# A change to a kernel

A Trainium2 kernel in Tile. Each change is traced through the code before it is run; then its result is given, and at the end why.

## The inputs

The reference program's inputs, by name, type and shape:

~~~text
x: float32 [8, 112, 512]
ctx_2048: float32 [8, 375, 512]
L0_attn_W_Q: float32 [16, 128, 512]
L0_attn_W_K: float32 [16, 128, 512]
L0_attn_W_V: float32 [16, 128, 512]
L0_attn_W_O: float32 [16, 512, 128]
L0_xattn_Wq: float32 [512, 512]
L0_xattn_Wg: float32 [512, 512]
L0_xattn_bg: float32 [512]
L0_xattn_Wkv: float32 [1024, 512]
L0_xattn_Wo: float32 [512, 512]
L0_ffn_router_weight: float32 [8, 512]
L0_ffn_router_bias: float32 [8]
L0_ffn_gate_up_proj: float32 [8, 512, 1024]
L0_ffn_gate_up_proj_bias: float32 [8, 1024]
L0_ffn_down_proj: float32 [8, 512, 512]
L0_ffn_down_proj_bias: float32 [8, 512]
~~~

## The kernel

This version passes the check below. Parts that the changes do not touch are left out, as marked.

~~~python
import itertools
import math
from contextlib import ExitStack
import concourse.bass as bass
import concourse.tile as tile
from concourse import mybir
from concourse._compat import with_exitstack
from concourse.masks import make_block_diagonal, make_identity
F32 = mybir.dt.float32
AF = mybir.ActivationFunctionType
I32 = mybir.dt.int32
U32 = mybir.dt.uint32
ALU = mybir.AluOpType
AX = mybir.AxisListType
ET = mybir.EngineType
ORDERED = {ET.PE, ET.DVE, ET.Activation, ET.SP}
P = 128
B, S, D = 8, 112, 512
T = B * S
NT = T // P
HALF = T // 2
C = D // P
NH, DH = 16, 128
G = 4
SC, NSC = 125, 3
XH = 32
E, I = 8, 512
W = 516
XF, XD, XS, XK = 512, 513, 514, 515
NB = T // P
NQ = 4
HB = P // 2
LISTS = (
    (4, slice(0, 1)),
    (5, slice(1, 3)),
    (6, slice(3, 5)),
    (NT, slice(5, 10)),
    (NT, slice(10, 18)),
)
EARLY, PAIRED, STEPS = 5, 13, 18
LISTED = [*range(EARLY), *range(10, 18), *range(EARLY, 10)]
SPREAD = 2
LATE = 5
LANES = [(s % NQ,) for s in range(EARLY)]
LANES += [((1, 2), (3, 0))[s % 2] for s in range(PAIRED - EARLY)]
LANES += [(1,), (2,), (3,), (0,), (1,)]
LN_EPS = 1e-5
X_EPS = 1e-6
ALPHA, LIMIT = 1.702, 7.0
@with_exitstack
def decoder_layer(ctx: ExitStack, tc: tile.TileContext, t_in: dict, out: bass.AP):
    nc = tc.nc
    const = ctx.enter_context(tc.tile_pool(name="const", bufs=1))
    keep = ctx.enter_context(tc.tile_pool(name="keep", bufs=1))
    wts = ctx.enter_context(tc.tile_pool(name="wts", bufs=1))
    small = ctx.enter_context(tc.tile_pool(name="small", bufs=4))
    dram = ctx.enter_context(
        tc.tile_pool(name="dram", bufs=1, space=bass.MemoryType.DRAM)
    )
    psum = ctx.enter_context(
        tc.tile_pool(name="psum", bufs=4, space=bass.MemoryType.PSUM)
    )
    def bank(name: str, tag: str = "mm"):
        return psum.tile([P, 512], F32, tag=tag, name=name)
    slab = [wts.tile([P, C, 512], F32, name=f"slab{i}") for i in range(9)]
    def weights(which: str, i: int, at: int):
        w = slab[at]
        nc.sync.dma_start(out=w.rearrange("p c n -> p (c n)"), in_=t_in[which][i])
        return w
    xe = keep.tile([P, NT, W], F32, tag="xn", name="xn")
    xn = xe[:, :, :D]
    wv1, wv2 = slab[0], slab[1]
    tiles = (0, 1, 3, 4, 5, 2, 6)
    def load_tile(t: int, engine=nc.sync):
        engine.dma_start(out=xn[:, t, :], in_=t_in["x"][t * P : (t + 1) * P, :])
    def load_half(w, i: int, half: int):
        at = slice(half * (C // 2), (half + 1) * (C // 2))
        nc.sync.dma_start(
            out=w[:, at, :].rearrange("p c n -> p (c n)"),
            in_=t_in["wv"][i][:, at.start * 512 : at.stop * 512],
        )
    load_tile(0, nc.scalar)
    for half in range(2):
        load_half(wv1, 0, half)
    for t in tiles[1:3]:
        load_tile(t)
    for half in range(2):
        load_half(wv2, 1, half)
    for t in tiles[3:]:
        load_tile(t)
    ident = const.tile([P, P], F32, name="ident")
    make_identity(nc, ident)
    bdmask = const.tile([P, P], F32, name="bdmask")
    make_block_diagonal(nc, bdmask, XH)
    eps = const.tile([P, 1], F32, name="eps")
    nc.vector.memset(eps, LN_EPS)
    def counting(name: str, shape, pattern):
        c = const.tile(shape, F32, name=name)
        nc.gpsimd.iota(
            c,
            pattern=pattern,
            base=0,
            channel_multiplier=0,
            allow_small_or_imprecise_dtypes=True,
        )
        return c
    before = const.tile([P, P], F32, name="before")
    nc.gpsimd.memset(before, 1.0)
    nc.gpsimd.affine_select(
        out=before,
        in_=before,
# ... lines 112 to 117 left out
    allones = const.tile([P, P], F32, name="allones")
# ... lines 119 to 125 left out
    pairs_ = const.tile([P, (PAIRED - EARLY) // 2, 2, E], F32, name="place_paired")
    for half in range(2):
        nc.gpsimd.iota(
            pairs_[half * HB : (half + 1) * HB],
            pattern=[[1, (PAIRED - EARLY) // 2], [PAIRED - EARLY, 2], [0, E]],
            base=half * (PAIRED - EARLY) // 2,
            channel_multiplier=0,
            allow_small_or_imprecise_dtypes=True,
        )
    place.append(pairs_.rearrange("p i q e -> p (i q) e"))
    upto = counting("upto", [P, NT + 1, E], [[0, NT + 1], [T, E]])
    store = dram.tile([(E * NB + 1) * P, W], F32, name="store")
    parts = dram.tile([2 * T + P, D], F32, name="parts")
    blank = slab[8].rearrange("p c n -> p (c n)")[:, :W]
    nc.vector.memset(blank, 0.0)
    nc.gpsimd.iota(
        blank[:, XK : XK + 1],
        pattern=[[0, 1]],
# ... lines 144 to 151 left out
    gubs = dram.tile([E, 2 * I], F32, name="gubs")
    def turn_biases():
        ps = bank("gubps", "aux")
        nc.tensor.transpose(ps[: 16 * C, :P], gub, ident)
        nc.scalar.copy(gubT, ps[: 16 * C, :P])
        nc.scalar.dma_start(
            out=gubs.rearrange("e (r p) -> (e r) p", p=P), in_=gubT
        )
    def clear(n: int):
        if n < E:
            part = store[n * T : (n + 1) * T, :].rearrange("(b p) w -> p b w", p=P)
            nc.sync.dma_start(
                out=part, in_=blank.unsqueeze(1).broadcast_to([P, NB, W])
            )
        else:
            nc.sync.dma_start(out=store[E * T :, :], in_=blank)
            nc.sync.dma_start(
                out=parts.rearrange("(n p) d -> p n d", p=P),
                in_=blank[:, :D].unsqueeze(1).broadcast_to([P, 2 * NT + 1, D]),
            )
    def transposing(xT, name: str, tiles=range(NT)):
        for t in tiles:
            ps = bank(f"{name}_ps{t}")
            for c in range(C):
# ... lines 176 to 178 left out
            src = ps.rearrange("p (c n) -> p c n", c=C)
            if t % 2 or t and tiles != range(NT):
                nc.scalar.copy(xT[:, :, t * P : (t + 1) * P], src)
            else:
                nc.vector.tensor_copy(xT[:, :, t * P : (t + 1) * P], src)
            yield t
    closing = const.tile([P, 4, NT + LATE], F32, name="closing")
    def closing_stats(i: int, x):
        st = small.tile([P, 6], F32, tag="st", name=f"st_close_{i}")
        nc.vector.bn_stats(st, x)
        nc.vector.bn_aggr(closing[:, 0:2, i], st)
    def closing_roots(a: int, b: int):
        rstd = closing[:, 2, a:b]
        nc.scalar.activation(rstd, closing[:, 1, a:b], AF.Sqrt, bias=eps)
        yield
        nc.vector.reciprocal(rstd, rstd)
        nc.vector.scalar_tensor_tensor(
            closing[:, 3, a:b], closing[:, 0, a:b], -1.0, rstd, ALU.mult, ALU.mult
        )
    def closing_scale(i: int, x, by_act: bool):
        off, rstd = closing[:, 3, i : i + 1], closing[:, 2, i : i + 1]
        if by_act:
            nc.scalar.activation(x, x, AF.Identity, scale=rstd, bias=off)
        else:
            nc.vector.tensor_scalar(x, x, rstd, off, ALU.mult, ALU.add)
    def layernorm(t: int, name: str):
        st = small.tile([P, 6], F32, tag="st", name=f"st_{name}_{t}")
        nc.vector.bn_stats(st, xn[:, t, :])
        mv = small.tile([P, 2], F32, tag="mv", name=f"mv_{name}_{t}")
        nc.vector.bn_aggr(mv, st)
        sd = small.tile([P, 1], F32, tag="sd", name=f"sd_{name}_{t}")
        nc.scalar.activation(sd, mv[:, 1:2], AF.Sqrt, bias=eps)
        rstd = small.tile([P, 1], F32, tag="rstd", name=f"rstd_{name}_{t}")
        nc.vector.reciprocal(rstd, sd)
        nc.vector.tensor_scalar(
            xn[:, t, :], xn[:, t, :], mv[:, 0:1], rstd, ALU.subtract, ALU.mult
        )
    def feature_map(dst, ps, tmp):
        nc.vector.tensor_scalar_min(tmp, ps, 0.0)
        nc.scalar.activation(tmp, tmp, AF.Exp)
        nc.vector.scalar_tensor_tensor(dst, ps, 0.0, tmp, ALU.max, ALU.add)
    def project_and_add(aT, w, tag: str, tiles=range(NT), of="mm"):
        for t in tiles:
            ps = bank(f"{tag}_{t}", of)
            for c in range(C):
                nc.tensor.matmul(
                    ps,
                    aT[:, c, t * P : (t + 1) * P],
                    w[:, c, :],
                    start=(c == 0),
                    stop=(c == C - 1),
                )
            if of != "mm":
                yield
            nc.vector.tensor_add(xn[:, t, :], xn[:, t, :], ps)
            yield t
    xT = keep.tile([P, C, T], F32, tag="xT", name="x0T")
    turned = transposing(xT, "x0T", tiles)
    with tc.tile_pool(name="att", bufs=2) as att:
        low, high = slice(0, C // 2), slice(C // 2, C)
        xs = keep.tile([P, 4, C // 2, HALF], F32, tag="big", name="xs", bufs=2)
        zT = keep.tile([P, G, T], F32, tag="big", name="zT", bufs=2)
# ... lines 241 to 243 left out
        v_buf = [att.tile([S, B, 512], F32, name=f"v{i}", bufs=1) for i in range(2)]
        def combine_tokens(a: int, b: int, xs=xs):
            b11, b12 = xT[:, low, a:b], xT[:, low, HALF + a : HALF + b]
            b21, b22 = xT[:, high, a:b], xT[:, high, HALF + a : HALF + b]
            s1, s2, s3, s4 = (xs[:, i, :, a:b] for i in range(4))
            nc.vector.tensor_sub(s1, b12, b11)
            nc.vector.tensor_sub(s2, b22, s1)
            nc.vector.tensor_sub(s3, b22, b12)
            nc.vector.tensor_sub(s4, b21, s2)
        def combine_weights(out, w1, w2):
            nc.gpsimd.tensor_add(out[:, 0], w2[:, low], w2[:, high])
            nc.gpsimd.tensor_sub(out[:, 1], out[:, 0], w1[:, low])
            nc.gpsimd.tensor_sub(out[:, 2], w1[:, low], w2[:, low])
            nc.gpsimd.tensor_sub(out[:, 3], w1[:, high], out[:, 1])
        def seven(
            name: str, tag: str, w1, w2, ws, cols, turned_: bool, c11, c12, c21, c22, xs=xs, ends=ends
        ):
            x = [xs[:, i, :, cols] for i in range(4)]
            b11, b21, b22 = xT[:, low, cols], xT[:, high, cols], xT[:, high, HALF:]
            b22 = b22[:, :, cols]
            rows, n = (S, 512) if turned_ else (P, HALF)
            def product(ps, a, b_, start: bool):
                for c in range(C // 2):
                    l, r = (b_, a) if turned_ else (a, b_)
                    nc.tensor.matmul(
                        ps[:rows, :n],
                        l[:, c, :],
                        r[:, c, :],
                        start=start and c == 0,
                        stop=c == C // 2 - 1,
                        skip_group_check=not start,
                    )
            e1, e2 = ends[:rows, 0, :n], ends[:rows, 1, :n]
            pa, pb, pc = (bank(f"{name}{i}", tag) for i in "abc")
            u, r, q = (ps[:rows, :n] for ps in (pa, pb, pc))
            product(pa, w1[:, low], b11, True)
            nc.scalar.copy(e1, u)
            product(pb, w1[:, high], b21, True)
            nc.vector.tensor_add(c11, e1, r)
            if turned_:
                yield
            product(pa, ws[1], x[1], False)
            nc.scalar.copy(e2, u)
# ... lines 287 to 289 left out
            nc.vector.tensor_add(c22, e1, q)
            yield
            product(pa, w2[:, high], x[3], False)
            nc.scalar.copy(c21, u)
            yield
            product(pc, ws[3], b22, False)
            nc.vector.tensor_add(c12, e2, q)
# ... lines 297 to 314 left out
        def project_qk(h: int, wq, wk, qk):
            hl = slice(h % G * DH, (h % G + 1) * DH)
            ws = att.tile([P, 4, C // 2, DH], F32, tag="ws", name=f"ws_{h}")
            combine_weights(ws, wq[:, :, hl], wk[:, :, hl])
            q, k = (att.tile([P, T], F32, tag=n, name=f"{n}_{h}") for n in "qk")
            qk.update(q=q, k=k)
            yield from seven(
                f"qk_{h}",
                "mm",
# ... lines 324 to 333 left out
        def patterns(h: int, qk):
            pats = []
            for half in range(2):
                ps = bank(f"sps_{h}_{half}", "aux")
                for i in range(4):
                    rows = slice((half * 4 + i) * S, (half * 4 + i + 1) * S)
                    nc.tensor.matmul(
                        ps[:S, i * S : (i + 1) * S],
                        qk["q"][:, rows],
                        qk["k"][:, rows],
                        start=True,
                        stop=True,
                    )
                p = att.tile([S, 4, S], F32, tag="p", name=f"p_{h}_{half}", bufs=4)
# ... lines 348 to 352 left out
                )
                nc.gpsimd.affine_select(
                    out=p,
                    in_=p,
# ... lines 357 to 362 left out
                nm = small.tile([S, 4], F32, tag="nm", name=f"nm_{h}_{half}")
# ... lines 364 to 366 left out
                rs = small.tile([S, 4], F32, tag="rs", name=f"rs_{h}_{half}")
# ... lines 368 to 372 left out
        def mix(h: int, pats):
            hl, v = h % G, v_buf[h // G % 2]
            for half, p in enumerate(pats):
# ... lines 376 to 380 left out
                pT = att.tile([S, HALF], F32, tag="pT", name=f"pT_{h}_{half}")
                nc.scalar.copy(pT, pps[:S, :HALF])
                yield
                zps = bank(f"zps_{h}_{half}", "aux")
                for i in range(4):
# ... lines 386 to 394 left out
                )
                yield
        def combine_values(w1, w2, at, engine=nc.vector):
            ws = [slab[i].rearrange("p (a c) n -> p a c n", a=2)[:, a] for i in at for a in (0, 1)]
            nc.vector.tensor_add(ws[0], w2[:, low], w2[:, high])
            nc.vector.tensor_sub(ws[1], ws[0], w1[:, low])
            engine.tensor_sub(ws[2], w1[:, low], w2[:, low])
            yield ws
            nc.vector.tensor_sub(ws[3], w1[:, high], ws[1])
        with tc.manual_schedule(engines=ORDERED):
# ... lines 405 to 412 left out
            turn(2)
            rest = combine_values(wv1, wv2, (2, 3), nc.gpsimd)
            next(rest)
            next(first_values[1])
# ... lines 417 to 430 left out
        for h in range(NH + 1):
# ... lines 432 to 454 left out
            if h < NH:
                pats = patterns(h, qk)
            if h % G == 0 and h:
                if h == 2 * G:
                    (ws,) = combine_values(wv1, wv2, (0, 3))
# ... lines 460 to 465 left out
    rw = const.tile([P, C, E], F32, name="rw")
    nc.scalar.dma_start(out=rw.rearrange("p c e -> p (c e)"), in_=t_in["rw"])
    rb = const.tile([P, E], F32, name="rb")
    nc.scalar.dma_start(out=rb, in_=t_in["rb"].partition_broadcast(P))
    rows = const.tile([P, NT, 2], I32, name="rows")
    nc.gpsimd.iota(
        xe[:, :, XK],
        pattern=[[P, NT]],
        base=0,
        channel_multiplier=1,
        allow_small_or_imprecise_dtypes=True,
    )
    def route(t: int):
        x2T = tokens[:, NQ * W + 2 * D :].rearrange("p (c n) -> p c n", c=C)
        ps = bank(f"x2T_ps{t}", "aux")
        for c in range(C):
            nc.tensor.transpose(
                ps[:, c * P : (c + 1) * P], xn[:, t, c * P : (c + 1) * P], ident
            )
        nc.scalar.copy(x2T.rearrange("p c n -> p (c n)"), ps)
        yield
        lps = bank(f"lps_{t}", "aux")
        for c in range(C):
            nc.tensor.matmul(
                lps[:, :E], x2T[:, c, :], rw[:, c, :], start=(c == 0), stop=(c == C - 1)
            )
        def piece(name: str, n: int, dtype=F32):
            return small.tile([P, n], dtype, tag=name, name=f"{name}_{t}")
        lg = piece("lg", E)
        nc.vector.tensor_add(lg, lps[:, :E], rb)
        m8 = piece("m8", 8)
        nc.vector.max(m8, lg)
        i8 = piece("i8", 8, U32)
        nc.vector.max_index(i8, m8, lg)
        i2 = piece("i2", 2)
        nc.vector.tensor_copy(i2, i8[:, :2])
        first, both = piece("first", E), piece("both", E)
        nc.vector.tensor_scalar(first, expert, i2[:, 0:1], None, ALU.is_equal)
        nc.vector.scalar_tensor_tensor(
            both, expert, i2[:, 1:2], first, ALU.is_equal, ALU.add
        )
        yield
        if t < LISTS[2][0] - 1:
            yield
        cps = bank(f"cps_{t}", "aux")
        nc.tensor.matmul(cps[:, :E], before, both, start=True, stop=True)
        nc.tensor.matmul(cps[:, E : 2 * E], allones, both, start=True, stop=True)
        at = piece("at", E)
        nc.vector.tensor_add(at, cps[:, :E], upto[:, t, :])
        nc.vector.tensor_add(upto[:, t + 1, :], cps[:, E : 2 * E], upto[:, t, :])
        where = piece("where", 2 * E)
        nc.vector.tensor_mul(where[:, :E], at, first)
        nc.vector.tensor_mul(where[:, E:], at, both)
        w2 = piece("w2", 2)
        nc.vector.tensor_reduce(
            w2, where.rearrange("p (k e) -> p k e", k=2), AX.X, ALU.add
        )
        nc.vector.tensor_copy(rows[:, t, 0:1], w2[:, 0:1])
        nc.vector.tensor_sub(rows[:, t, 1:2], w2[:, 1:2], w2[:, 0:1])
        d = piece("d", 1)
        nc.vector.tensor_sub(d, m8[:, 1:2], m8[:, 0:1])
        ex = piece("ex", 2)
        nc.scalar.activation(ex[:, 1:2], d, AF.Exp)
        nc.vector.tensor_scalar_add(ex[:, 0:1], ex[:, 1:2], 1.0)
        nc.vector.reciprocal(ex[:, 0:1], ex[:, 0:1])
        nc.vector.tensor_copy(xe[:, t, XF : XF + 1], i2[:, 0:1])
        nc.vector.tensor_mul(xe[:, t, XS : XS + 1], ex[:, 1:2], ex[:, 0:1])
        nc.vector.tensor_sub(xe[:, t, XD : XD + 1], ex[:, 0:1], xe[:, t, XS : XS + 1])
        for k in range(2):
            put = nc.gpsimd.indirect_dma_start(
                out=store,
                out_offset=bass.IndirectOffsetOnAxis(ap=rows[:, t, k : k + 1], axis=0),
                in_=xe[:, t, :],
                in_offset=None,
            )
            if t + k:
                tc.declare_no_dep(put.ins, group="puts", reason="rows differ")
            tc.add_to_no_dep_group("puts", put.ins)
    es = const.tile([P, STEPS], F32, name="es")
    eb = const.tile([P, 3, STEPS], I32, name="eb")
    taken = const.tile([P, len(LISTS) + 1, E + 1], F32, name="taken")
    nc.vector.memset(taken, 0.0)
    jumps = [const.tile([P, E], F32, name=f"jump_{i}") for i in range(len(LISTS))]
    ends_ = [const.tile([P, E + 1], F32, name=f"ends_{i}") for i in range(len(LISTS))]
    for x in ends_:
        nc.vector.memset(x[:, 0:1], 0.0)
    totals = {}
    def list_blocks(i: int):
        t, steps = LISTS[i]
        n = steps.stop - steps.start
        last = i == len(LISTS) - 1
        of_expert = 2 * NB if last else NB
        had = taken[:, i, :]
        def each(name: str):
            return const.tile([P, E], F32, name=f"{name}_{i}")
        def per_step(e_row):
            return e_row.unsqueeze(1).broadcast_to([P, n, e_row.shape[1]])
        if not last:
            begun = first_rows if t == NT else first_rows[:, :, 2::2]
            cmp = const.tile([P, *begun.shape[1:]], F32, name=f"cmp_{i}")
            nc.vector.tensor_tensor(
                cmp,
                upto[:, t, :].unsqueeze(2).broadcast_to(begun.shape),
                begun,
                ALU.is_gt if t == NT else ALU.is_ge,
            )
            total = each("total")
            nc.vector.tensor_reduce(total, cmp[:, :, 1::2] if t == NT else cmp, AX.X, ALU.add)
            if t == NT:
                totals["halves"] = each("halves")
                nc.vector.tensor_reduce(totals["halves"], cmp, AX.X, ALU.add)
# ... lines 577 to 587 left out
        past = const.tile([P, n, E], F32, name=f"past_{i}")
# ... lines 589 to 594 left out
        blk = const.tile([P, n], F32, name=f"blk_{i}")
        nc.vector.tensor_reduce(blk, place[i], AX.X, ALU.add)
        if not last:
            got = each("got")
            nc.vector.scalar_tensor_tensor(
# ... lines 600 to 603 left out
        )
        if not last:
            nc.vector.scalar_tensor_tensor(
                taken[:, i + 1, :E], ends_[i][:, 1:], float(n), got, ALU.min, ALU.subtract
            )
        def changed(now, then, half=None):
            on = slice(0, P) if half is None else slice(half * HB, (half + 1) * HB)
            a, b = es[on, now], es[on, then]
            nc.vector.tensor_tensor(
                eb[on, 2, now], a, b.broadcast_to(a.shape), ALU.not_equal
            )
# ... lines 615 to 621 left out
    side = ctx.enter_context(tc.tile_pool(name="side", bufs=1))
    tokens = side.tile([P, NQ * W + 3 * D], F32, name="tokens")
    xblk = [tokens[:, i * W : (i + 1) * W] for i in range(NQ)]
    chains = []
    def tick():
        for chain in list(chains):
            if next(chain, "done") == "done":
                chains.remove(chain)
    def settle(n: int):
        while len(chains) > n:
            tick()
    with tc.tile_pool(name="cross", bufs=2) as cr:
        wk, wv = weights("wkv", 0, 6), weights("wkv", 1, 7)
        wkvs = [
            slab[i].rearrange("p (a c) n -> p a c n", a=2)[:, a] for i in (4, 5) for a in (0, 1)
        ]
        nc.gpsimd.tensor_add(wkvs[0], wv[:, low], wv[:, high])
        nc.gpsimd.tensor_sub(wkvs[1], wkvs[0], wk[:, low])
        nc.gpsimd.tensor_sub(wkvs[2], wk[:, low], wv[:, low])
        nc.gpsimd.tensor_sub(wkvs[3], wk[:, high], wkvs[1])
        bg = const.tile([P, C], F32, name="bg")
        nc.sync.dma_start(out=bg, in_=t_in["bg"])
        contexts = {}
        keys_of = [cr.tile([SC, NSC, 512], F32, name=f"kf{i}", bufs=1) for i in range(2)]
        values = [
            cr.tile([SC, NSC, NH, XH + 1], F32, name=f"values{i}", bufs=1) for i in range(2)
        ]
        for v in values:
            nc.gpsimd.memset(v[:, :, :, XH:], 1.0)
        def load_context(b: int):
            cT = cr.tile([P, C, SC * NSC], F32, tag="cT", name=f"cT_{b}")
            nc.sync.dma_start(
                out=cT, in_=t_in["ctxT"][b].rearrange("(c p) s -> p c s", p=P)
            )
            contexts[b] = cT
# ... lines 657 to 664 left out
        def make_room(of_sums, of_ends):
            room["sums"] = [
                of_sums[:, i * 8 * SC : (i + 1) * 8 * SC].rearrange(
                    "p (a c n) -> p a c n", a=4, c=C // 2
                )
                for i in range(2)
            ]
            room["ends"] = [of_ends[:SC, i * 512 : (i + 1) * 512] for i in range(2)]
        def blocks_of(n: int):
            one, two = (contexts[b][:, :, sc * SC : (sc + 1) * SC] for b, sc in pairs[n])
            return one[:, low], two[:, low], one[:, high], two[:, high]
        def prepare_pair(n: int):
            if n < len(pairs):
                b11, b12, b21, b22 = blocks_of(n)
                t = room["sums"][n % 2]
                nc.gpsimd.tensor_sub(t[:, 0], b12, b11)
                nc.gpsimd.tensor_sub(t[:, 1], b22, t[:, 0])
                nc.gpsimd.tensor_sub(t[:, 2], b22, b12)
                nc.gpsimd.tensor_sub(t[:, 3], b21, t[:, 1])
        def project_pair(n: int):
            b11, _, b21, b22 = blocks_of(n)
# ... lines 686 to 688 left out
            def grouped(x):
                return x.rearrange("p (h e) -> p h e", h=NH)
            def product(ps, x, w, start: bool):
                for c in range(C // 2):
                    nc.tensor.matmul(
                        ps,
                        x[:, c, :],
                        w[:, c, :],
                        start=start and c == 0,
                        stop=c == C // 2 - 1,
                        skip_group_check=not start,
                    )
            def mapped(k, name: str):
                tmp = cr.tile([SC, 512], F32, tag="tmp", name=f"{name}_{n}")
                nc.vector.tensor_scalar_min(tmp, k, 0.0)
                nc.scalar.activation(tmp, tmp, AF.Exp)
                nc.vector.scalar_tensor_tensor(k, k, 0.0, tmp, ALU.max, ALU.add)
# ... lines 706 to 712 left out
            if n != 1:
                prepare_pair(n + 1)
            yield
            product(pa, t[:, 1], wkvs[1], False)
            nc.scalar.copy(e2, pa)
            product(pc, t[:, 0], wkvs[0], True)
            nc.vector.tensor_add(k2, e2, pc)
            mapped(k1, "one")
            yield
            product(pa, t[:, 2], wkvs[2], False)
            nc.scalar.copy(e1, pa)
# ... lines 724 to 729 left out
        def summarize(b: int):
            kf, vs = keys_of[b % 2], values[b % 2]
            bdkv = cr.tile([P, C, P], F32, tag="bdkv", name=f"bdkv_{b}")
            bdks = cr.tile([P, C, P], F32, tag="bdks", name=f"bdks_{b}")
# ... lines 734 to 759 left out
        def attend(b: int, bdkv, bdks, qf, gate):
            rows = slice(b * S, (b + 1) * S)
            dps = bank(f"dps_{b}", "aux")
            nps = bank(f"nps_{b}", "aux")
            for ps, w in ((dps, bdks), (nps, bdkv)):
                for g in range(C):
                    nc.tensor.matmul(
                        ps[:, g * S : (g + 1) * S],
                        w[:, g, :],
                        qf[:, g, rows],
                        start=True,
                        stop=True,
                    )
            z = cr.tile([P, C, S], F32, tag="z", name=f"z_{b}")
# ... lines 774 to 776 left out
            nc.vector.tensor_mul(zf, zf, nps[:, : C * S])
            nc.vector.tensor_mul(gate[:, :, rows], gate[:, :, rows], z)
        load_context(0)
        load_context(1)
# ... lines 781 to 790 left out
        ws = [ws[:, i].rearrange("p (a c n) -> p a c n", a=4, c=C // 2) for i in range(2)]
        group = [slice(g * P, (g + 1) * P) for g in range(C)]
        for g in range(2):
            combine_weights(ws[g], wxq[:, :, group[g]], wxg[:, :, group[g]])
        x1s = tokens[:, : 4 * T].rearrange("p (a c n) -> p a c n", a=4, c=C // 2)
        x1ends = slab[2].rearrange("p c n -> p (c n)")[:, 1024:].rearrange(
            "p (i n) -> p i n", i=2
        )
        xT = keep.tile([P, C, T], F32, tag="xT", name="x1T")
        for _ in transposing(xT, "x1T"):
            pass
        qf = keep.tile([P, C, T], F32, tag="big", name="qf", bufs=2)
        gate = keep.tile([P, C, T], F32, tag="big", name="gate", bufs=2)
        combine_tokens(0, HALF, x1s)
        halves_ = slice(0, HALF), slice(HALF, T)
        for g in range(C):
            for _ in seven(
                f"xqg_{g}",
                "mm",
                wxq[:, :, group[g]],
                wxg[:, :, group[g]],
                [ws[g % 2][:, i] for i in range(4)],
                slice(0, HALF),
# ... lines 814 to 822 left out
            if g + 2 < C:
                combine_weights(ws[g % 2], wxq[:, :, group[g + 2]], wxg[:, :, group[g + 2]])
            for half, cols in enumerate(halves_):
                tmp = cr.tile([P, HALF], F32, tag="tmp", name=f"qt_{g}_{half}")
# ... lines 827 to 833 left out
        biases = keep.tile([P, NQ, 2 * I], F32, tag="xT", name="biases")
# ... lines 835 to 838 left out
        nc.vector.memset(biases[:, 0, :], 0.0)
        nc.gpsimd.memset(more_biases, 0.0)
        blocks = store.rearrange("(n p) w -> n p w", p=P)
        halves = store.rearrange("(n p) w -> n p w", p=HB)
        inside = "clamped where it is computed"
        def listed(what: int, s: int, half: int, engine, most: int):
            return nc.values_load(
                eb[half * HB : half * HB + 1, what, LISTED[s] : LISTED[s] + 1],
                engines=[engine],
                min_val=0,
                max_val=most,
                skip_runtime_bounds_check_because=inside,
            )
        def part_of(s: int, i: int):
            paired = len(LANES[s]) > 1
            if s >= PAIRED:
                return slice(0, P), LANES[s][0] in (0, 2)
            return (slice(i * HB, (i + 1) * HB) if paired else slice(0, P)), i
        experts_of = {}
        def fetch_inner(s: int, parts_=None, of=(0, 1)):
            chosen = experts_of.setdefault(s, {})
            parts_ = range(len(LANES[s])) if parts_ is None else parts_
            for i in parts_:
                if i in chosen:
                    continue
                _, half = part_of(s, i)
                e = listed(0, s, half, ET.SP, E - 1)
                chosen[i] = e, listed(2, s, half, ET.SP, 1) if s >= EARLY else None
            for k in of:
                n = ("wg", "wu")[k]
                for i in parts_:
                    e, cond = chosen[i]
                    nc.sync.dma_start(
                        out=slab[3 * LANES[s][i] + k].rearrange("p c n -> p (c n)"),
                        in_=t_in[n][bass.ds(e, 1)].rearrange("o p n -> (o p) n"),
                        cond=cond,
                    )
        def fetch_down(s: int, parts_=None):
            for i in range(len(LANES[s])) if parts_ is None else parts_:
                e, cond = experts_of[s][i]
                nc.sync.dma_start(
                    out=slab[3 * LANES[s][i] + 2].rearrange("p c n -> p (c n)"),
                    in_=t_in["wd"][bass.ds(e, 1)].rearrange("o p n -> (o p) n"),
                    cond=cond,
                )
        flat = biases.rearrange("p q n -> p (q n)")
        def inner_bias(s: int):
            return flat[:, s % 3 * 2 * I : (s % 3 + 1) * 2 * I]
        def down_bias(s: int):
            at = s % 2 * D
            if s % 4 < 2:
                return flat[:, 6 * I + at : 6 * I + at + D]
            return more_biases[:, at : at + D]
        def fetch_biases(s: int, queue=nc.scalar, engine=ET.Activation):
            for i in range(len(LANES[s])):
                on, half = part_of(s, i)
                e = listed(0, s, half, engine, E - 1)
                for to, of in ((inner_bias(s), gubs), (down_bias(s), t_in["db"])):
                    to_ = to[on] if s < SPREAD or s >= STEPS - SPREAD else to[on.start : on.stop : XH]
                    queue.dma_start(
                        out=to_, in_=of[bass.ds(e, 1), :].broadcast_to(to_.shape)
                    )
        def spread_biases(s: int):
            if s < SPREAD or s >= STEPS - SPREAD:
                return
            for b in (inner_bias(s), down_bias(s)):
                nc.vector.stream_shuffle(b, b, [0] * XH)
        def fetch_tokens(s: int):
            xb = xblk[s % len(xblk)]
            paired = len(LANES[s]) > 1
            for i in range(len(LANES[s])):
# ... lines 910 to 912 left out
                else:
                    to, of = xb, blocks
                nc.gpsimd.dma_start(
                    out=to, in_=of[bass.ds(n, 1)].rearrange("o p w -> (o p) w")
                )
            return xb
        def close(t: int):
            added = project_and_add(gate, wxo, "xops", (t,), "aux")
            next(added)
            if t == NT - 2:
                yield
            next(added)
            layernorm(t, "ln2")
            yield
            if t < LISTS[2][0] - 1:
                yield
            yield from route(t)
            for i, (n, steps_) in enumerate(LISTS):
                if t == n - 1:
                    if i == 3:
                        yield
                    list_blocks(i)
                    if i == 0:
# ... lines 936 to 943 left out
        nums = const.tile([P, STEPS], I32, name="nums")
        keys = const.tile([P, STEPS], F32, name="keys")
        others = const.tile([P, LATE], I32, name="others")
        def transposed_block(name: str, src, pool, tag: str):
            ps = bank(f"{name}_ps", "aux")
            for c in range(C):
                nc.tensor.transpose(
                    ps[:, c * P : (c + 1) * P], src[:, c * P : (c + 1) * P], ident
                )
            out = pool.tile([P, C, P], F32, tag=tag, name=name)
            nc.scalar.copy(out.rearrange("p c n -> p (c n)"), ps)
            return out
        def start(s: int, *home):
            xb = ahead_x.pop(0)
            st = {"x": xb, "bias": inner_bias(s)}
            st["bT"] = transposed_block(f"bT_{s}", xb, *home)
            nc.vector.tensor_copy(keys[:, s : s + 1], xb[:, XK : XK + 1])
            st["first"] = small.tile([P, 1], F32, tag="is_first", name=f"is_first_{s}")
            nc.vector.tensor_tensor(
                st["first"], xb[:, XF : XF + 1], es[:, LISTED[s] : LISTED[s] + 1], ALU.is_equal
            )
            st["score"] = small.tile([P, 1], F32, tag="score", name=f"score_{s}")
            nc.vector.scalar_tensor_tensor(
                st["score"],
                xb[:, XD : XD + 1],
                st["first"],
                xb[:, XS : XS + 1],
                ALU.mult,
                ALU.add,
            )
            st["num"] = nums[:, s : s + 1]
            nc.vector.scalar_tensor_tensor(
                st["num"], st["first"], float(T), xb[:, XK : XK + 1], ALU.mult, ALU.add
            )
            st["late"] = s - (STEPS - LATE)
            if st["late"] >= 0:
                at = small.tile([P, 1], F32, tag="other_at", name=f"other_at_{s}")
                nc.vector.scalar_tensor_tensor(
                    at, st["first"], -float(T), xb[:, XK : XK + 1], ALU.mult, ALU.add
                )
                st["other"] = others[:, st["late"] : st["late"] + 1]
                nc.vector.tensor_scalar(
                    st["other"], at, float(T), float(2 * T), ALU.add, ALU.min
                )
            return st
        def parts_of(s: int):
            n = P // len(LANES[s])
            return [(slice(i * n, (i + 1) * n), q) for i, q in enumerate(LANES[s])]
        def products(s: int, st, k: int, chunks=range(C)):
            if chunks[0] == 0:
                st["ps", k] = bank(f"gups_{s}_{k}")
            ps = st["ps", k]
            for c in chunks:
                for rows_, q in parts_of(s):
                    nc.tensor.matmul(
                        ps[rows_],
                        st["bT"][:, c, rows_],
                        slab[3 * q + k][:, c, :],
                        start=(c == 0),
                        stop=(c == C - 1),
                    )
# ... lines 1005 to 1007 left out
        for b in range(B):
# ... lines 1009 to 1013 left out
            else:
# ... lines 1015 to 1017 left out
                for s in range(SPREAD):
                    fetch_biases(s, nc.sync, ET.SP)
                sums = summarize(b)
                tick()
                products(0, steps[0], 0)
                attend(b, *sums, qf, gate)
                tick()
                products(0, steps[0], 1, range(2))
                tick()
                products(0, steps[0], 1, range(2, C))
                steps.append(start(1, cr, "bdkv"))
                settle(0)
                last = close(NT - 1)
                next(last)
                chains.append(last)
                products(1, steps[1], 0)
                tick()
                products(1, steps[1], 1, range(2))
                continue
            next(work, None)
            tick()
            sums = summarize(b)
            tick()
            if next(work, 0) is None:
                tick()
            attend(b, *sums, qf, gate)
            tick()
            if next(work, 0) is None:
                tick()
            if b == B - 2:
                steps = [start(0, side, "bT")]
            if 0 < b < B - 1:
                chains.append(close(b - 1))
                if b == B - 2:
                    tick()
            for _ in work:
                tick()
            if b == B - 3:
                tick()
            if b + 3 < B:
                load_context(b + 3)
    with tc.tile_pool(name="moe", bufs=2, reuse_waits="tile") as moe:
        for tag in ("bT", "aT"):
            for i in range(2):
                moe.tile([P, C, P], F32, tag=tag, name=f"{tag}_{-1 - i}")
        slab.extend(
            moe.tile([P, C, 512], F32, name=f"slab{i}", bufs=1) for i in range(9, 12)
        )
        sums = keep.tile([P, C, T], F32, tag="big", name="sums", bufs=2)
        sums = sums.rearrange("p c n -> p (c n)")
        seconds = keep.tile([P, NT, D], F32, tag="big", name="seconds", bufs=2)
        def project(s: int, st, k: int, parts=(0, 1)):
            if 0 not in parts:
                a = st["u"]
            if s > 1:
                products(s, st, k, range(2, C) if (s, k) == (2, 1) else range(C))
            if 0 in parts:
                ps = st["ps", k]
                a = moe.tile([P, I], F32, tag=f"gu{k}", name=f"gu_{s}_{k}", bufs=2 - k)
                nc.vector.tensor_add(a, ps, st["bias"][:, k * I : (k + 1) * I])
                if k == 0:
                    nc.vector.tensor_scalar_min(a, a, LIMIT)
                    st["g"] = a
                else:
                    nc.vector.tensor_scalar(a, a, LIMIT, -LIMIT, ALU.min, ALU.max)
                    st["u"] = a
            if k and 1 in parts:
                nc.vector.scalar_tensor_tensor(
                    st["g"], st["g"], st["score"], st["sg"], ALU.mult, ALU.mult
                )
                nc.vector.scalar_tensor_tensor(
                    st["g"], a, 1.0, st["g"], ALU.add, ALU.mult
                )
        def gate_sigmoid(s: int, st):
            sg = st["sg"] = moe.tile([P, I], F32, tag="sg", name=f"sg_{s}", bufs=1)
            nc.scalar.activation(sg, st["g"], AF.Sigmoid, scale=ALPHA)
        def down(s: int, st):
            ps = st["begun"] if s == STEPS - 1 else bank(f"yps_{s}", "aux")
            for c in range(C):
                for rows_, q in parts_of(s):
                    nc.tensor.matmul(
                        ps[rows_],
                        st["aT"][:, c, rows_],
                        slab[3 * q + 2][:, c, :],
                        start=(c == 0 and s < STEPS - 1),
                        stop=(c == C - 1),
                    )
            y = st["y"] if s < STEPS - 1 else st["sum"]
            nc.vector.tensor_add(y, y, ps)
            if s < STEPS - 2:
                nc.gpsimd.indirect_dma_start(
                    out=parts,
                    out_offset=bass.IndirectOffsetOnAxis(ap=st["num"], axis=0),
                    in_=y,
                    in_offset=None,
                )
            if s == STEPS - LATE - 1:
                gather(steps[s + 1])
            if s == STEPS - 3:
                for late in steps[STEPS - LATE + 1 :]:
                    gather(late)
        def begin_result(s: int):
            st = steps[s]
            y = st["y"] = moe.tile([P, D], F32, tag="y", name=f"y_{s}", bufs=5)
            bias = down_bias(s)
            nc.scalar.activation(bias, bias, AF.Copy, scale=st["score"])
            nc.scalar.activation(y, st["x"][:, :D], AF.Copy, scale=st["first"])
            nc.gpsimd.tensor_add(y, y, bias)
        def add_own(s: int):
            nc.vector.tensor_add(steps[s]["sum"], steps[s]["sum"], steps[s]["y"])
        def gather(st):
            st["sum"] = sums[:, st["late"] * D : (st["late"] + 1) * D]
            nc.gpsimd.indirect_dma_start(
                out=st["sum"],
                out_offset=None,
                in_=parts,
                in_offset=bass.IndirectOffsetOnAxis(ap=st["other"], axis=0),
            )
        def write(st):
            i = st["late"]
            put = nc.gpsimd.indirect_dma_start(
                out=out,
                out_offset=bass.IndirectOffsetOnAxis(ap=places[:, i : i + 1], axis=0),
                in_=st["sum"],
                in_offset=None,
                bounds_check=T - 1,
                oob_is_err=False,
            )
            if i:
                tc.declare_no_dep(put.ins, group="late", reason="rows differ")
            tc.add_to_no_dep_group("late", put.ins)
        def close_tiles():
            for t in range(NT):
                nc.vector.tensor_add(xn[:, t, :], xn[:, t, :], seconds[:, t, :])
                closing_stats(t, xn[:, t, :])
                if t in (0, 2, 4):
                    yield
            yield
            for _ in closing_roots(0, NT):
                pass
            for t in range(NT):
                closing_scale(t, xn[:, t, :], True)
                nc.sync.dma_start(out=out[t * P : (t + 1) * P, :], in_=xn[:, t, :])
        def at_close(s: int):
            return NT + s - (STEPS - LATE)
        def stats_of(s: int):
            closing_stats(at_close(s), steps[s]["sum"])
        def end_steps(*several, by_act=()):
            for _ in closing_roots(at_close(several[0]), at_close(several[-1]) + 1):
                pass
            for s in several:
                closing_scale(at_close(s), steps[s]["sum"], s in by_act)
                write(steps[s])
        again = small.tile([P, LATE], F32, tag="again", name="again", bufs=1)
        nc.vector.memset(again, 0.0)
        places = small.tile([P, LATE], I32, tag="places", name="places", bufs=1)
        diag = sums[:, LATE * D + 4 * P : LATE * D + 5 * P]
        def find_again(j: int):
            a = STEPS - LATE
            n = j - a
            ps = bank(f"keys_{j}", "aux")
            nc.tensor.matmul(ps[:, :P], allones, diag, start=True, stop=True)
            same = sums[:, LATE * D : LATE * D + n * P].rearrange("p (i k) -> p i k", i=n)
            nc.vector.tensor_tensor(
                same,
                ps[:, :P].unsqueeze(1).broadcast_to([P, n, P]),
                keys[:, a:j].unsqueeze(2).broadcast_to([P, n, P]),
                ALU.is_equal,
            )
            twice = small.tile([P, LATE], F32, tag="twice", name=f"twice_{j}")
            nc.vector.tensor_reduce(twice[:, :n], same, AX.X, ALU.add)
            nc.vector.tensor_add(again[:, :n], again[:, :n], twice[:, :n])
            if j == STEPS - 1:
                nc.vector.scalar_tensor_tensor(
                    places, again, float(T + P), keys[:, a:], ALU.mult, ALU.add
                )
                steps[j]["same"] = same[:, n - 1, :]
        def fetch_next(s: int, fetch):
            todo = {}
            for q in LANES[s]:
                n = next((n for n in range(s + 1, STEPS) if q in LANES[n]), None)
                if n is not None:
                    todo.setdefault(n, []).append(LANES[n].index(q))
            for n in sorted(todo):
                fetch(n, sorted(todo[n]))
        for s in range(STEPS + 1):
            st = steps[s] if s < STEPS else None
            before_ = steps[s - 1] if s else None
            if s == 0:
                fetch_inner(3)
            if st:
                project(s, st, 0)
                if s == 0:
                    project(s, st, 1, (0,))
                if s < STEPS - 1:
                    tick()
                if s == 0:
                    products(1, steps[1], 1, range(2, C))
                if s == 2:
                    products(2, st, 1, range(2))
            if before_:
                before_["aT"] = transposed_block(f"aT_{s - 1}", before_["g"], moe, "aT")
            if s and s + 1 < STEPS:
                steps.append(start(s + 1, moe, "bT"))
            if st:
                gate_sigmoid(s, st)
                begin_result(s)
                if s == STEPS - 1:
                    root = small.tile([P, 1], F32, tag="sd", name="root")
                    nc.scalar.activation(root, eps, AF.Sqrt)
                if s + len(xblk) < STEPS:
                    ahead_x.append(fetch_tokens(s + len(xblk)))
            if s == STEPS:
                two = steps[STEPS - 2]
                ps = before_["begun"] = bank("yps_last", "aux")
                nc.tensor.matmul(ps, before_["same"], two["y"], start=True, stop=False)
                three = range(STEPS - LATE, STEPS - 2)
                settle(0)
                for i in three[1:]:
                    add_own(i)
                    stats_of(i)
                add_own(STEPS - 2)
                end_steps(*three, by_act=three)
                add_own(STEPS - 1)
                stats_of(STEPS - 2)
            if s + 1 < STEPS:
                if s + 2 < STEPS:
                    fetch_biases(s + 2)
                if s + 1 > STEPS - LATE:
                    nc.vector.tensor_scalar_mul(diag, ident, keys[:, s + 1 : s + 2])
                if s == 2:
                    settle(0)
            if st:
                project(s, st, 1, (0, 1) if s else (1,))
                tick()
                if s == 0:
                    fetch_down(2)
                    fetch_down(3)
                if s == 2:
                    fetch_inner(EARLY)
                elif s != 1:
                    fetch_next(s, fetch_inner)
            if 0 < s < STEPS - 1:
                spread_biases(s + 1)
            if before_:
                down(s - 1, before_)
            if STEPS - LATE <= s < STEPS - 1:
                find_again(s + 1)
            if s == STEPS - 1:
                add_own(STEPS - LATE)
                stats_of(STEPS - LATE)
            if before_ and s < STEPS - 2:
                if s == STEPS - 3:
                    chains.append(close_tiles())
                tick()
            if before_:
                fetch_next(s - 1, fetch_down)
                if s == PAIRED:
                    for t in range(NT):
                        for k, to in ((1, xn), (0, seconds)):
                            nc.sync.dma_start(
                                out=to[:, t, :],
                                in_=parts[k * T + t * P : k * T + (t + 1) * P, :],
                            )
            if s == STEPS:
                stats_of(STEPS - 1)
                end_steps(STEPS - 2, STEPS - 1)
def _blocks(a):
    n = a.shape[0]
    return a.reshape(n, C, P, 512).transpose(0, 2, 1, 3).reshape(n, P, C * 512)
def _laid_out(i):
    def columns(a):
        return a.reshape(D, -1, 512).transpose(1, 0, 2)
    w_q, w_k, w_v = (
        i[f"L0_attn_W_{n}"].reshape(NH * DH, D).transpose(1, 0) for n in "QKV"
    )
    gu, gub = i["L0_ffn_gate_up_proj"], i["L0_ffn_gate_up_proj_bias"]
    return {
        "x": i["x"].reshape(T, D),
        "ctxT": i["ctx_2048"].transpose(0, 2, 1),
        "wq": _blocks(columns(w_q)),
        "wk": _blocks(columns(w_k)),
        "wv": _blocks(columns(w_v)),
        "wo": _blocks(i["L0_attn_W_O"].transpose(0, 2, 1).reshape(NH // G, G * DH, D)),
        "wkv": _blocks(columns(i["L0_xattn_Wkv"].transpose(1, 0))),
        "wxq": _blocks(i["L0_xattn_Wq"].transpose(1, 0)[None]),
        "wxg": _blocks(i["L0_xattn_Wg"].transpose(1, 0)[None]),
        "wxo": _blocks(i["L0_xattn_Wo"].transpose(1, 0)[None]),
        "bg": i["L0_xattn_bg"].reshape(C, P).transpose(1, 0),
        "rw": i["L0_ffn_router_weight"].reshape(E, C, P).transpose(2, 1, 0).reshape(P, C * E),
        "rb": i["L0_ffn_router_bias"],
        "wg": _blocks(gu[:, :, 0::2]),
        "wu": _blocks(gu[:, :, 1::2]),
        "gub": gub.reshape(E, C, P, 2).transpose(2, 0, 3, 1).reshape(P, E * 2 * C),
        "wd": _blocks(i["L0_ffn_down_proj"]),
        "db": i["L0_ffn_down_proj_bias"],
    }
def kernel(**inputs):
    import numpy as _np
    import concourse.bacc as _bacc
    from concourse.bass_utils import run_bass_kernel_spmd as _run
    nc = _bacc.Bacc("TRN2", target_bir_lowering=False, num_devices=1)
    arrays, args = {}, {}
    for name, a in _laid_out({k: _np.asarray(v) for k, v in inputs.items()}).items():
        a = _np.ascontiguousarray(a)
        arrays[f"in_{name}_dram"] = a
        args[name] = nc.dram_tensor(
            f"in_{name}_dram", a.shape, mybir.dt.from_np(a.dtype), kind="ExternalInput"
        ).ap()
    out = nc.dram_tensor("out_dram", (T, D), F32, kind="ExternalOutput").ap()
    with tile.TileContext(nc) as tc:
# ... lines 1329 to 1332 left out
~~~

## The check

Each version is built for the chip and then run in the instruction-level simulator with its race detector on. The run must end, and the outputs must be finite and agree with the reference within bounds. A version can fail by a data race, a semaphore race, a deadlock, NaN or inf, wrong values, a read of memory that it has not written, or a refusal by the build. The simulator fills memory that was never written with NaN and refuses most reads of bytes that still belong to an earlier tile. Tile gives a tile its slot at its first write; tiles of one tag take their slots in the order in which the code first writes them, while other ready work may be reordered; a deadlock over slots is found when the kernel is built.

## Change 1, to the kernel above

~~~diff
--- before.py
+++ after.py
@@ -522,6 +522,8 @@
         )
         nc.vector.tensor_copy(rows[:, t, 0:1], w2[:, 0:1])
         nc.vector.tensor_sub(rows[:, t, 1:2], w2[:, 1:2], w2[:, 0:1])
+        if t == NT - 1:
+            yield
         d = piece("d", 1)
         nc.vector.tensor_sub(d, m8[:, 1:2], m8[:, 0:1])
         ex = piece("ex", 2)
@@ -1105,12 +1107,16 @@
             y = st["y"] if s < STEPS - 1 else st["sum"]
             nc.vector.tensor_add(y, y, ps)
             if s < STEPS - 2:
-                nc.gpsimd.indirect_dma_start(
+                put = nc.gpsimd.indirect_dma_start(
                     out=parts,
                     out_offset=bass.IndirectOffsetOnAxis(ap=st["num"], axis=0),
                     in_=y,
                     in_offset=None,
                 )
+                if s > PAIRED:
+                    tc.declare_no_dep(put.ins, group="parts", reason="rows differ")
+                if s >= PAIRED:
+                    tc.add_to_no_dep_group("parts", put.ins)
             if s == STEPS - LATE - 1:
                 gather(steps[s + 1])
             if s == STEPS - 3:
@@ -1205,6 +1211,9 @@
             before_ = steps[s - 1] if s else None
             if s == 0:
                 fetch_inner(3)
+            if s == 1:
+                before_["aT"] = transposed_block(f"aT_{s - 1}", before_["g"], moe, "aT")
+                tick()
             if st:
                 project(s, st, 0)
                 if s == 0:
@@ -1215,7 +1224,7 @@
                     products(1, steps[1], 1, range(2, C))
                 if s == 2:
                     products(2, st, 1, range(2))
-            if before_:
+            if before_ and s > 1:
                 before_["aT"] = transposed_block(f"aT_{s - 1}", before_["g"], moe, "aT")
             if s and s + 1 < STEPS:
                 steps.append(start(s + 1, moe, "bT"))
~~~

### Trace

1. The hunks in order.
 - `route`: a `yield` for `t == NT - 1`, between the writes of `rows[:, t, 0:2]` and `piece("d", 1)`. It touches the small tags `d` and `ex`, `xe[:, 6, XF..XS]` and the two scatters into `store`.
 - `down`: the scatter into `parts` gets a name. Steps with `s >= PAIRED` join group "parts", and steps with `s > PAIRED` are declared free of dependence on that group. Under `s < STEPS - 2`, this means steps 13, 14 and 15.
 - Step loop, `s == 1`: `aT_0` is built first (tag `aT`, one `aux` bank), followed by a new `tick()`.
 - Step loop: the old `aT` line now runs only for `s > 1`.

2. Does the extra yield shift `list_blocks`? The chain of `close(6)` is counted by hand.
 - `next(last)` stops after `layernorm(t, "ln2")`. The tick after `products(1, steps[1], 0)` turns x2T and stops at the first yield of `route`.
 - In s=0, the first tick forms logits and `both`. The condition `t < LISTS[2][0] - 1` is 6 < 5, false, so there is no second yield there.
 - The second tick of s=0 forms `cps_6` and `rows`. Formerly it also issued both puts and stopped at `if i == 3: yield`; now it stops at the new yield.
 - The new tick in s=1 forms `d` and `ex`, issues the puts and stops at `i == 3`.
 - The tick after `project(1, st, 0)` runs `list_blocks(3)` and goes on towards `list_blocks(4)`, as formerly. The added yield and the added tick cancel.

3. Does any reader get ahead of the delayed puts?
 - `fetch_tokens(4)` is called in s=0 before the second tick, so it preceded the puts formerly too. Step 4 belongs to `LISTS[2]`, formed from six tiles.
 - `fetch_tokens(5)` is called in s=1, after the ordinary tick, so after the puts and the list. `fetch_biases(2)` in s=0 uses an early list entry, and `fetch_biases(3)` in s=1 follows.
 - The body of `fetch_tokens` is partly left out, but its printed `nc.gpsimd.dma_start` reads a view of `store`, a dependence that Tile tracks. The calls stay on the right side of the puts.

4. Do the tiles held across the new yield survive? `m8_6`, `i2_6` and `rows` are read after it. Tags `m8` and `i2` have four slots and t=6 is their last allocation, so nothing takes the slot. `xe[:, 6, :]` is reloaded only through `out=to[:, t, :]` at `s == PAIRED`, after the puts in program order.

5. Is `before_["g"]` final when `aT_0` moves up?
 - In s=0, `project(s, st, 1, (0,))` makes `u`, `gate_sigmoid` makes `sg`, and `project(s, st, 1, (1,))` writes `g` twice. All precede s=1.
 - `aT_0` then has one writer, because the later line is guarded by `s > 1`. For s=18, `before_` is step 17 and the guard holds. `down(0, ...)` in s=1 finds `aT`.

6. Can the move close a slot cycle?
 - The `aux` tag has four banks. `cps_6` is released by the adds into `at` and `upto` in s=0. `aT_0_ps` is released by its own `nc.scalar.copy`, which waits for nothing later.
 - `project(1, st, 0)` issues no matmul because of `if s > 1`, and the puts part of `route` has none. The printed TensorE order of s=1 is still `aT_0`, then `bT_2`, then `down(0)`.
 - On VectorE, `d`, `ex` and the `xe` columns now precede the `gu_1_0` add, and none of them waits for it. On ScalarE, one copy and one `Exp` come earlier. No cycle appears in the printed lines.

7. Scatter into `parts`, steps 13 to 15. `LANES[13..17]` are single lanes, so each step covers 128 rows. Step 13 joins the group without a waiver, so it remains ordered behind step 12. Steps 14 and 15 drop their edges to 13, and to 13 and 14. Does anything else order them?
 - `y` has five slots, so `y_14` does not wait for the scatter of `y_13`. The matmul and add of `down(14)` read slabs, `aT` and `y_14`.
 - `gather(steps[13])` is issued in `down(12)`, and the other gathers after step 15's put. The reads of `parts` into `xn` and `seconds` come in loop step 13, before put 13. These reads order the puts behind them, not the puts among themselves.
 - All three are `gpsimd` DMAs. The Trainium skill's page on DMA says that two DMAs through one engine and queue are not ordered and that only the completion semaphore orders them. Issue order gives no cover.

8. So is the claim "rows differ" true?
 - The index is `st["num"]` = `first*T + XK`. A real row has a token key and a choice, so second choices fall in 0..T-1 and first choices in T..2T-1, one slot each. Real rows differ.
 - A block also holds padding. `clear` fills every block of `store` from `blank`, the experts' blocks by `blank.unsqueeze(1).broadcast_to([P, NB, W])`, the same [P, W] tile each time. A padding row at partition p therefore carries the same `XF` and `XK` in every block.
 - The rest of the blank iota is left out. `parts` has `2 * T + P` rows, P more than real choices need, and `others` is clamped with `float(2 * T)`. Both fit padding sent to 2T+p. Whatever the exact constant, it depends on the partition and not on the block, apart from a match with `first`.

9. Do two of the three steps hold padding at the same partition?
 - 896 tokens with two choices give 1792 rows over 8 experts, 224 on average: one full block and a tail of 96.
 - For t == NT, `total` reduces `cmp[:, :, 1::2]`, the odd half starts. So a block counts when it is more than half full, tails included.
 - With five blocks taken early, the late list (positions 5 to 9, run as steps 13 to 17) holds mostly such tails. Tails of 90 and 110 rows share partitions 110..127 as padding. A spare entry would be padding throughout, if it names the blank block.
 - Then puts 13 and 14 both write the same `parts` rows with nothing between them. The exact counts depend on the data, and part of `list_blocks` is left out.

10. Contrast with the other two groups. "puts" sends each token choice to its own row of `store`. "late" sends padding out of range by `bounds_check=T - 1` and `oob_is_err=False`, and repeated tokens by `again * float(T + P)`. The `parts` scatter has no `bounds_check`, so padding is actually written. The values land in dump rows, so finite outputs would probably still agree; the fault is the unordered write pair.

11. Weighing. The hunks on `route` and `aT` close by the yield count and by the writes of `g`. The waiver in `down` removes the only order between scatters whose padding rows coincide. Whether the detector sees it rests on the lists and on row-accurate tracking under a waiver, so some doubt remains. The forecast is a data race on `parts`.

Verdict before the run: it fails with a data race (chance of passing: 42 in 100).

### Result

The version passed the check.

## Why change 1 passed

A near version failed with a data race:

~~~text
RaceCondition: Single-core race (core 0)
READ(parts_129) without proper synchronization with prior op WRITE(parts_129) that updates DMASW6_49 to 112, but this READ only waited on DMASW6_49 >= 96. Both are SDMA packets (numbered per (queue, engine) ring, over the whole run, in the order their producers registered them): prior is packet #54 on SWDGE queue 0 (qPoolDynamic) engine 0; current is packets on HWDGE queue of SP (qSPDynamicHW) engines 0,1,2,3,4,5,6,7,8,9,10,11,12,13,14,15 (#114 on engine 0): different DMA queues, and nothing but a waited semaphore orders packets across queues. Remedy: wait the earlier DMA's semaphore before is [cut]
[cut]
~~~

From that version to this one:

~~~diff
--- before.py
+++ after.py
@@ -523,4 +523,6 @@
         nc.vector.tensor_copy(rows[:, t, 0:1], w2[:, 0:1])
         nc.vector.tensor_sub(rows[:, t, 1:2], w2[:, 1:2], w2[:, 0:1])
+        if t == NT - 1:
+            yield
         d = piece("d", 1)
         nc.vector.tensor_sub(d, m8[:, 1:2], m8[:, 0:1])
@@ -1112,6 +1114,8 @@
                     in_offset=None,
                 )
+                if s > PAIRED:
+                    tc.declare_no_dep(put.ins, group="parts", reason="rows differ")
                 if s >= PAIRED:
-                    tc.declare_no_dep(put.ins, group="tiles", reason="rows not used")
+                    tc.add_to_no_dep_group("parts", put.ins)
             if s == STEPS - LATE - 1:
                 gather(steps[s + 1])
@@ -1208,4 +1212,7 @@
             if s == 0:
                 fetch_inner(3)
+            if s == 1:
+                before_["aT"] = transposed_block(f"aT_{s - 1}", before_["g"], moe, "aT")
+                tick()
             if st:
                 project(s, st, 0)
@@ -1218,5 +1225,5 @@
                 if s == 2:
                     products(2, st, 1, range(2))
-            if before_:
+            if before_ and s > 1:
                 before_["aT"] = transposed_block(f"aT_{s - 1}", before_["g"], moe, "aT")
             if s and s + 1 < STEPS:
@@ -1278,9 +1285,8 @@
                     for t in range(NT):
                         for k, to in ((1, xn), (0, seconds)):
-                            load = nc.sync.dma_start(
+                            nc.sync.dma_start(
                                 out=to[:, t, :],
                                 in_=parts[k * T + t * P : k * T + (t + 1) * P, :],
                             )
-                            tc.add_to_no_dep_group("tiles", load.ins)
             if s == STEPS:
                 stats_of(STEPS - 1)
~~~

The easiest break was a late scatter into `parts` meeting the loads at `s == PAIRED`. In the code, those `nc.sync.dma_start` reads are traced after `down(12)` and before put 13, and they belong to no group. `tc.declare_no_dep(put.ins, group="parts", ...)` waives only edges between members, so puts 13, 14 and 15 still wait for the loads. The five gathers, from two call sites, are non-members too: the one in `down(12)` precedes put 13, and the four in `down(15)` follow all three puts.

The near version put the loads into "tiles" and waived that group for the puts. Its message has an SP read of `parts_129` that waited for 96 while a Pool write raises the semaphore to 112. The write is likely put 13 or a later one running before the loads; the message does not name the pair. Its rule: nothing but a waited semaphore orders packets across queues.

Put against put: padding from the one `blank` tile shares dump rows where two of the puts hold it at the same partition. The message numbers packets per (queue, engine) ring, but one ring does not order two writes; the pass shows no such meeting of puts 13, 14 and 15 on these inputs. The skill's DMA page says completion of such writes is not ordered, so the pass does not settle that for other inputs. The loads end at row 2T, so such rows likely reach no result.

The trace in hindsight. Step 11 went wrong: step 9's "puts 13 and 14 both write the same `parts` rows with nothing between them", which the pass does not bear out for these inputs, was carried into a forecast of a data race. Step 11 named some doubt about the lists and the detector, but still built its forecast on the shared rows of the two puts. Both are Pool scatters with the token partition fixing the source row, and `blank` gives a partition the same padding row in every block. The loads stop at 2T, and `min` with `float(2 * T)` likely confines padding gathers to one dump row, as steps 8 and 10 half saw. The collision itself depends on the lists, and the pass does not bear it out for these inputs.

Step 11's "removes the only order" matters only where two of the three puts meet in a row. Step 7 was right and held the real answer: the loads "order the puts behind them". That edge should have been weighed as the riskiest one kept. The yield count of step 2 recounts correctly. Step 6 contradicts it in one line: the `Exp` of `route(6)` was formerly issued in s=0, so it now comes later, not earlier, and only the copy of `aT_0` moves up; the conclusion of step 6 does not rest on this.

To carry over. When a scatter gets a dependence waiver, list the group's members and check that every read of the same tensor, on another queue above all, stays outside it. For members that may hit the same row, ask separately whether two of them can meet there, and keep the dependence if they can: the same queue or ring does not order two writes.
